# A change to a kernel

A Trainium2 kernel in raw Bass. Each change is traced through the code before it is run; then its result is given, and at the end why.

## The inputs

From the reference program:

~~~python
kernel_name = 'mk_xattn_seq_d4_seqx_r4_0947b1'
~~~

The reference program's inputs, by name, type and shape:

~~~text
x: float32 [4, 512, 256]
ctx_1024: float32 [4, 512, 256]
mask_BxSxS_ik0: int32 [4, 512, 512]
mask_BxSxS2_if1: int32 [4, 512, 512]
mask_BxSxS2_ik0: int32 [4, 512, 512]
L0_xattn_Wq1: float32 [16, 256, 16]
L0_xattn_Wk1: float32 [16, 256, 16]
L0_xattn_Wv1: float32 [16, 256, 16]
L0_xattn_Wq2: float32 [16, 256, 16]
L0_xattn_Wk2: float32 [16, 256, 16]
L0_xattn_Wv2: float32 [16, 256, 16]
L0_xattn_ln1_g: float32 [256]
L0_xattn_ln1_b: float32 [256]
L0_xattn_ln2_g: float32 [256]
L0_xattn_ln2_b: float32 [256]
L0_xattn_ln3_g: float32 [256]
L0_xattn_ln3_b: float32 [256]
L0_xattn_fc1_w: float32 [256, 256]
L0_xattn_fc1_b: float32 [256]
L0_xattn_fc2_w: float32 [256, 256]
L0_xattn_fc2_b: float32 [256]
L1_xattn_norm1_w: float32 [256]
L1_xattn_norm2_w: float32 [256]
L1_xattn_norm3_w: float32 [256]
L1_xattn_sa_wq: float32 [256, 256]
L1_xattn_sa_wk: float32 [256, 256]
L1_xattn_sa_wv: float32 [256, 256]
L1_xattn_sa_wo: float32 [256, 256]
L1_xattn_ca_wq: float32 [256, 256]
L1_xattn_ca_wk: float32 [256, 256]
L1_xattn_ca_wv: float32 [256, 256]
L1_xattn_ca_wo: float32 [256, 256]
L1_xattn_gate_w: float32 [8, 256]
L1_xattn_exp_w1: float32 [8, 1024, 256]
L1_xattn_exp_w2: float32 [8, 256, 1024]
L1_xattn_sh_w1: float32 [1024, 256]
L1_xattn_sh_w2: float32 [256, 1024]
L2_xattn_sa_wq: float32 [256, 256]
L2_xattn_sa_bq: float32 [256]
L2_xattn_sa_wk: float32 [256, 256]
L2_xattn_sa_bk: float32 [256]
L2_xattn_sa_wv: float32 [256, 256]
L2_xattn_sa_bv: float32 [256]
L2_xattn_sa_wo: float32 [256, 256]
L2_xattn_sa_bo: float32 [256]
L2_xattn_ca_wq: float32 [256, 256]
L2_xattn_ca_bq: float32 [256]
L2_xattn_ca_wk: float32 [256, 256]
L2_xattn_ca_bk: float32 [256]
L2_xattn_ca_wv: float32 [256, 256]
L2_xattn_ca_bv: float32 [256]
L2_xattn_ca_wo: float32 [256, 256]
L2_xattn_ca_bo: float32 [256]
L2_xattn_ff_w1: float32 [256, 1024]
L2_xattn_ff_b1: float32 [1024]
L2_xattn_ff_w2: float32 [1024, 256]
L2_xattn_ff_b2: float32 [256]
L2_xattn_ln1_g: float32 [256]
L2_xattn_ln1_b: float32 [256]
L2_xattn_ln2_g: float32 [256]
L2_xattn_ln2_b: float32 [256]
L2_xattn_ln3_g: float32 [256]
L2_xattn_ln3_b: float32 [256]
L3_xattn_Wq: float32 [256, 256]
L3_xattn_bq: float32 [256]
L3_xattn_Wk: float32 [256, 256]
L3_xattn_bk: float32 [256]
L3_xattn_Wv: float32 [256, 256]
L3_xattn_bv: float32 [256]
L3_xattn_gamma: float32 [256]
L3_xattn_beta: float32 [256]
~~~

## The kernel

This version passes the check below. Parts that the changes do not touch are left out, as marked.

~~~python
from contextlib import ExitStack
import concourse.bass as bass
from concourse import mybir
F32 = mybir.dt.float32
F32R = mybir.dt.float32r
BF16 = mybir.dt.bfloat16
I32 = mybir.dt.int32
U32 = mybir.dt.uint32
ALU = mybir.AluOpType
ACT = mybir.ActivationFunctionType
AX = mybir.AxisListType
B, S, D = 4, 512, 256
P = 128
KB = D // P
QT = S // P
NT = B * QT
E, HID = 8, 4 * D
HB = HID // P
SLOTS = 512
G = SLOTS // P
GS = 2 * G
BIG = float(2 ** 66)
WQ, WK, WV, WO, WEND = 0, 256, 512, 768, 1024
SELW = 512 + 64
PARTS = ((0, 0), (1, 0), (0, 1))
ROW_HIGH, ROW_PEN, ROW_LOW = 3, 7, 35
# ... lines 27 to 29 left out
        self.name, self.dk, self.causal, self.mask, self.length = name, dk, causal, mask, length
# ... lines 31 to 34 left out
        self.couples = self.per_group // 2
        self.halves = QT * self.couples
# ... lines 37 to 44 left out
ATT = [
# ... lines 46 to 61 left out
FEED = {"f0": Feed(D // P, masked=True), "moe": Feed(HB, E + 1), "f2": Feed(HB)}
ORDER = ["a0", "a1", "f0", "a2", "a3", "moe", "a4", "a5", "f2", "a6"]
BLOCKS = [["a0", "a1"], ["f0"], ["a2", "a3"], ["moe"], ["a4", "a5"], ["f2"], ["a6"]]
PER_TURN = 2
TURNS = E // PER_TURN
class Signal:
    def __init__(self, sem, per, unit=1, after=None):
        self.sem, self.per, self.unit, self.base = sem, per, unit, {}
# ... lines 70 to 74 left out
    def at(self, st, b, k):
        b, off = b if isinstance(b, tuple) else (b, 0)
        per = self.per.get(st, 0) * self.unit
        return b * per + (self.base[st] + off * per + k * self.unit)
class Tally:
    def __init__(self, sem, unit=1):
        self.sem, self.unit, self.count, self.value = sem, unit, 0, {}
    def mark(self, *key):
        self.count += self.unit
        self.value[key] = self.count
    def at(self, *key):
        return self.sem, self.value.get(key, 0)
# ... lines 87 to 89 left out
def timetable(a):
    h, out = a.halves, []
    step = h // 4
    for qt in range(QT):
# ... lines 94 to 101 stand in the diff
    out += [(2 * h, "cnld", 2, 0), (2 * h, "tokens", 2, 0), (2 * h + 2 * step, "norms", 2, 0),
            (2 * h + 3 * step, "kvld", 2, 0), (3 * h, "x", 2, 0), (3 * h, "x", 2, 1)]
    out += [(3 * h + step, "c", 2, 0), (3 * h + step, "c", 2, 1), (3 * h + 2 * step, "q", 2, 0),
            (3 * h + 3 * step, "k", 2, 0)]
    out += [(0, "wload", 0, 0), (1, "wscale", 0, 0), (2 * h + 3, "rawload", 0, 0)]
    return out
def wanted(work, a, st, b, first):
# ... lines 109 to 114 left out
def schedule(stages, base):
    units = [(st, b) for st in stages for b in range(B)]
    end = base + len(units)
    halves = ATT[int(stages[0][1:])].halves
    couples = halves // QT
    for j in range(4 * base - 6, 4 * end + 2):
# ... lines 121 to 124 left out
        for t, work, ahead, n in timetable(ATT[int(stages[0][1:])]):
            beside.setdefault(t, []).append((work, ahead, n))
        for h in range(halves):
            if there(j):
                yield ("ST", j, h)
            if there(j + 2):
                yield ("S", j + 2, h)
# ... lines 132 to 138 stand in the diff
                k = m + ahead
                if base <= k < end:
                    st, b = units[k - base]
                    if wanted(work, ATT[int(st[1:])], st, b, st == stages[0]):
                        yield (work, k, n)
            kb = h // couples - 1
            if h % couples == 0:
                if kb >= 0 and there(j):
# ... lines 147 to 153 stand in the diff
        return ctx.enter_context(nc.sbuf_tensor(name, shape, dt))
    def sem(name):
        return ctx.enter_context(nc.semaphore(name))
# ... lines 157 to 163 left out
    def tally(name, unit=1):
        return Tally(sem(name), unit)
# ... lines 166 to 168 left out
    wcol = sb("wcol", [P, 2, 6], F32)
# ... lines 170 to 176 left out
    identf = sb("identf", [P, P], F32)
# ... lines 178 to 196 left out
    OB = ctx.enter_context(nc.psum_tensor("outputs", [P, S], F32))
    RING = [SB[n // 2][:, n % 2, :] for n in range(4)]
    OUTS = [RB[0], RB[1], OB, RB[2]]
    c_first = sem("c_first")
    c_const = sem("c_const")
    c_x0 = sem("c_x0")
    c_x = sem("c_x")
# ... lines 204 to 209 stand in the diff
    c_rD = tally("c_rD")
    c_st = tally("c_st")
    c_exp = tally("c_exp")
# ... lines 213 to 219 stand in the diff
    c_squares = tally("c_squares")
    c_sums = tally("c_sums")
    c_normed = tally("c_normed")
    c_cn = tally("c_cn", 16)
    c_cs = tally("c_cs")
    c_kv = tally("c_kv", 16)
    c_mask = tally("c_mask", 16)
    c_maskb = tally("c_maskb")
# ... lines 228 to 267 left out
    def wait_x(eng, st, b):
        before = ORDER[ORDER.index(st) - 1]
# ... lines 270 to 296 left out
    def centre(dve, st, b, qt):
        r = qt % 2
        dve.wait_ge(c_rstd.sem, c_rstd.at(st, b, qt + 1))
        dve.wait_ge(c_xout.sem, c_xout.at(st, b, max(qt - 1, 0)))
        dve.tensor_scalar(xh[:, r, :], y[:, r, :], mv[:, r, 0:1], rstd[:, r, :], ALU.subtract,
                          ALU.mult).then_inc(c_xh.sem, 1)
    def load_expert(sp, st, e):
        f = FEED[st]
        if f.experts == 1:
            sp.dma_start(wcolf[:, 0:f.hb], io[f"{st}col"]).then_inc(c_rawb, 16)
            sp.dma_start(wrowf[:, :, :], io[f"{st}row"]).then_inc(c_rawb, 16)
        src = io[f"{st}w"] if f.experts == 1 else io[f"{st}w"][bass.ds(e, 1), :, :].rearrange("o p n -> (o p) n")
        sp.dma_start(raw[:, 0:f.width], src).then_inc(c_raw, 16)
    def attention_block(mem, stages):
        def sb(name, shape, dt):
            return mem.enter_context(nc.sbuf_tensor(f"{name}_{stages[0]}", shape, dt))
        base = sum(B * len(s) for s in BLOCKS[:BLOCKS.index(stages)] if s[0][0] == "a")
        units = {base + n: unit for n, unit in enumerate((st, b) for st in stages for b in range(B))}
        a0 = att[stages[0]]
        heads, slot, group, couples, halves = a0.heads, a0.slot, a0.per_group, a0.couples, a0.halves
        first, last = stages[0] == ORDER[0], stages[-1] == ORDER[-1]
        length = a0.length
        masked = a0.mask is not None
        number = sum(s[0][0] == "a" for s in BLOCKS[:BLOCKS.index(stages)])
# ... lines 321 to 332 stand in the diff
        o = sb("o", [P, 2, D], F32)
        oTn = sb("oTn", [P, 2, KB, P], F32)
        rinv = sb("rinv", [P, heads, 1], F32)
# ... lines 336 to 339 left out
        if length:
            cn = sb("cn", [P, QT, D], F32)
            amax = sb("amax", [P, 2, QT], F32)
            qz = sb("qz", [P, 2, 32], F32R)
# ... lines 344 to 348 left out
        work = list(schedule(stages, base))
        ring, turns = {}, []
        for kind, j, n in work:
# ... lines 352 to 355 left out
            elif kind in RINGED:
                ring[kind, j, n] = len(turns)
                by = "D" if kind == "V" and att[units[j][0]].bias else RINGED[kind][n]
                turns.append(({"A": c_rA, "D": c_rD}[by], (kind, j, n)))
        for given, key in turns:
            c_ring.mark(*key)
            given.mark(*key)
# ... lines 363 to 369 stand in the diff
                c_exp.mark(j, n)
            if kind == "PV":
                c_pv.mark(j, n)
            if kind == "oT":
# ... lines 374 to 386 stand in the diff
                if a.length:
                    c_keep.mark(j)
                if a.kv == "mctx":
                    c_cs.mark(j)
                if a.rms:
                    c_squares.mark(j)
# ... lines 393 to 406 left out
            if kind == "ln":
# ... lines 408 to 412 left out
                if last and n == QT - 1:
                    c_out.mark(j)
            if kind == "y" and not att[units[j][0]].ln:
                x_done[(*units[j], n)] = c_rD.at("y", j, n)
        def scores_bank(j, h):
            return SB[((j - 4 * base) * halves + h) % 2]
        def halves_before(j, h, n):
            return divmod(j * halves + h - n, halves)
# ... lines 421 to 427 stand in the diff
                k = n % 2
                sp.dma_start(wt[:, k, :, :], io[f"w{n}"]).then_inc(c_w[k], 16)
                sp.dma_start(wcol[:, k, :], io[f"col{n}"]).then_inc(c_w[k], 16)
                sp.dma_start(wrow[:, k, :, :], io[f"row{n}"]).then_inc(c_w[k], 16)
            def same(src, count):
                return src.unsqueeze(1).to_broadcast([src.shape[0], count, src.shape[1]])
            def stack(j):
                m, u = divmod(j, 4)
                blk = u // 2
                done = c_stack[j % 2].sem
                sp.wait_ge(*c_hi.at("k", m, blk))
# ... lines 439 to 468 stand in the diff
                sp.dma_start(identf[:, :], io["identf"]).then_inc(c_first, 16)
                weights(0)
                for dst, name in ((identb, "identb"), (causal, "causal"), (iota, "iota"), (gw, "gw"),
                                  (iota8, "iota8"), (norm3, "norm3")):
# ... lines 473 to 484 stand in the diff
                if kind == "mrows":
                    minimum_rows(j)
                if kind == "kvld":
                    _, b, _, _ = stage_of(j)
                    sp.wait_ge(*c_ring.at("V", j - 1, 1))
                    sp.dma_start(kvT[:, :, :], io["ctxT"][b:b + 1, :, :, :]
                                 .rearrange("o p k n -> (o p) k n")).then_inc(c_kv.sem, 16)
                if kind == "cnld":
                    _, b, _, _ = stage_of(j)
                    sp.wait_ge(*c_ring.at("c", j - 1, 1))
                    sp.dma_start(cn[:, :, :], io["ctx"][b:b + 1, :, :]
                                 .rearrange("o (q p) d -> p (o q) d", p=P)).then_inc(c_cn.sem, 16)
                if kind == "maskld":
                    _, b, a, _ = stage_of(j)
# ... lines 499 to 501 left out
                if kind == "wload":
                    st, b, _, _ = stage_of(j)
                    before = ORDER[ORDER.index(st) - 1]
# ... lines 505 to 508 left out
                if kind == "ln" and last and n == QT - 1:
                    _, b, _, _ = stage_of(j)
# ... lines 511 to 517 left out
        def _(pool):
            def scale(n):
                a, k = ATT[n], n % 2
                wait_weights(pool, n)
                wq = wt[:, k, :, WQ:WK]
                pool.tensor_scalar(wq, wq, -a.dk ** -0.5, None, ALU.mult)
                pool.tensor_scalar(wcol[:, k, 0:KB], wcol[:, k, 0:KB], -a.dk ** -0.5, None, ALU.mult)
                pool.drain()
                pool.sem_inc(c_ready, 1)
            if first:
                for s in (c_xs, c_sq, c_rstd, c_xout):
                    pool.sem_inc(s.sem, s.start)
                for eps, column in eps_of.items():
                    pool.memset(column, eps)
# ... lines 532 to 544 stand in the diff
                    scale(int(st[1:]) + 1)
                if kind == "tokens":
                    st, b, a, _ = stage_of(j)
                    tiles = X[:, b * QT:(b + 1) * QT, :]
                    if a.rms:
                        wait_x(pool, st, b)
                        pool.wait_ge(*c_ring.at("x", j - 1, 1))
                        pool.tensor_tensor(xs[:, :, :], tiles, tiles, ALU.mult).then_inc(c_squares.sem, 1)
                    if a.kv == "mctx":
                        pool.wait_ge(*c_keep.at(j))
                        pool.wait_ge(*c_cn.at(j))
                        pool.tensor_tensor(cn[:, :, :], cn[:, :, :], keep[:, 1, b * QT:(b + 1) * QT].unsqueeze(2)
                                           .to_broadcast([P, QT, D]), ALU.mult).then_inc(c_cs.sem, 1)
                if kind == "norms":
                    st, b, a, _ = stage_of(j)
                    pool.wait_ge(*c_sums.at(j))
                    pool.tensor_tensor(rs4[:, :], ms[:, :], minus_half[:, :], ALU.pow)
                    pool.drain()
# ... lines 563 to 565 left out
                if kind == "maskcv":
                    pool.wait_ge(*c_mask.at(j))
                    pool.wait_ge(*c_rD.at("S", 4 * (j - 2) + 3, halves - 1, 1))
# ... lines 569 to 583 left out
        def _(pe):
            def bank_free(*key):
                n = ring[key]
                if n >= 3:
                    given, before = turns[n - 3]
                    pe.wait_ge(*given.at(*before))
            def key_scores(j, h):
                m, u = divmod(j, 4)
                _, _, a, _ = stage_of(m)
# ... lines 593 to 597 left out
                for e in range(2):
                    rows, g = a.place(u, 2 * p + e)
                    last = pe.matmul(scores_bank(j, h)[:, e, q0:S], K[rows, g, kb * P:(kb + 1) * P],
                                     Q[rows, g, q0:S], start=True, stop=not (a.causal or a.mask is not None))
                if not (a.causal or a.mask is not None):
                    last.then_inc(c_st.sem, 1)
            def key_penalties(j, h):
                m, u = divmod(j, 4)
                _, _, a, _ = stage_of(m)
                kb, _ = divmod(h, couples)
                q0 = a.since(kb)
                if a.mask is not None and u == 0 and h == 0:
                    pe.wait_ge(*c_rA.at("mT", m, QT - 1))
                for e in range(2):
                    out = scores_bank(j, h)[:, e, :]
                    if a.causal:
                        last = pe.matmul(out[:, q0:q0 + P], causal[:, :], identb[:, :], start=False, stop=True)
                    if a.mask is not None:
                        last = pe.matmul(out, identb[:, :], maskT[:, m % 2, kb, :], start=False, stop=True)
                if a.causal or a.mask is not None:
                    last.then_inc(c_st.sem, 1)
            def query_scores(j, n):
                m, u = divmod(j, 4)
                _, _, a, _ = stage_of(m)
                qt, p = divmod(n, couples)
# ... lines 623 to 628 stand in the diff
                    last = pe.matmul(bank("S", j, n, e)[:, 0:w], Q[rows, g, qt * P:(qt + 1) * P],
                                     K[rows, g, 0:w], start=True, stop=not a.causal)
                    if not a.causal:
                        last.then_inc(c_ring.sem, 1)
                if a.causal:
                    for e in range(2):
                        pe.matmul(bank("S", j, n, e)[:, w - P:w], identb[:, :], causal[:, :],
                                  start=False, stop=True).then_inc(c_ring.sem, 1)
            def outputs(j, kb):
                m, u = divmod(j, 4)
                _, _, a, _ = stage_of(m)
                q0 = a.since(kb)
                pe.wait_ge(*c_exp.at(j, (kb + 1) * couples - 1))
                if kb == 0:
                    pe.wait_ge(*c_oT.at(j - 1))
                    if u == 0:
                        given = c_rD if a.bias else c_rA
                        pe.wait_ge(*given.at("V", m, 1))
                for x in range(group):
                    c = (u * group + x) * slot
                    last = pe.matmul(OB[x * slot:(x + 1) * slot, q0:S], V[:, m % 2, kb, c:c + slot],
                                     probT[:, kb % 2, x, q0:S], start=(kb == 0), stop=(kb == QT - 1))
                last.then_inc(c_pv.sem, 1)
            if first:
# ... lines 653 to 660 stand in the diff
                if kind == "exp":
                    key_penalties(j, n)
                if kind == "S":
                    query_scores(j, n)
                if kind == "PV":
                    outputs(j, n)
                if kind not in RINGED:
                    continue
# ... lines 669 to 676 stand in the diff
                    if n == 0:
                        if a.rms:
                            pe.wait_ge(*c_normed.at(j))
                        else:
                            wait_x(pe, st, b)
                    for qt in range(QT):
                        src = xs[:, qt, :] if a.rms else X[:, b * QT + qt, :]
                        last = pe.transpose(out[:, qt * P:(qt + 1) * P], src[:, n * P:(n + 1) * P], identf[:, :])
                if kind == "c":
                    if n == 0:
                        pe.wait_ge(*c_cs.at(j))
                    for qt in range(QT):
                        last = pe.transpose(out[:, qt * P:(qt + 1) * P], cn[:, qt, n * P:(n + 1) * P], identf[:, :])
                if kind in ("q", "k"):
                    if n == 0 and kind == "q":
                        pe.wait_ge(c_ready, int(st[1:]) + 1)
                        pe.wait_ge(*c_rA.at("x", j, 0))
                        pe.wait_ge(*c_rD.at("x", j, 1))
                    if n == 0 and kind == "k" and a.kv == "ctx":
                        pe.wait_ge(*c_kv.at(j))
                    if n == 0 and kind == "k" and a.kv == "mctx":
                        pe.wait_ge(*c_rA.at("c", j, 0))
                        pe.wait_ge(*c_rD.at("c", j, 1))
                    src = xT if kind == "q" or a.kv == "self" else kvT
                    c0 = (WQ if kind == "q" else WK) + n * P
                    for kb in range(KB):
                        last = pe.matmul(out[:, :], wt[:, k, kb, c0:c0 + P], src[:, kb, :],
                                         start=(kb == 0), stop=(kb == KB - 1))
                if kind == "V":
                    src = xT if a.kv == "self" else kvT
                    for e in range(2):
                        t = 2 * n + e
                        for kb in range(KB):
                            last = pe.matmul(out[:, e * D:(e + 1) * D], src[:, kb, t * P:(t + 1) * P],
                                             wt[:, k, kb, WV:WO], start=(kb == 0), stop=(kb == KB - 1))
                if kind == "mT":
                    if n == 0:
                        pe.wait_ge(*c_maskb.at(j))
                    for qt in range(QT):
                        last = pe.matmul(out[:, qt * P:(qt + 1) * P], maskb[:, j % 2, qt, n * P:(n + 1) * P],
                                         identb[:, :], start=True, stop=True)
                if kind == "len":
                    pe.wait_ge(*c_qz.at(j, n))
# ... lines 720 to 726 stand in the diff
                    for g in range(G):
                        last = pe.transpose(out[:, g * P:(g + 1) * P], oT[:, g, n * P:(n + 1) * P], identf[:, :])
                if kind == "ot":
                    pe.wait_ge(*c_rD.at("on", j, n))
                    for kb in range(KB):
                        last = pe.transpose(out[:, kb * P:(kb + 1) * P], o[:, n % 2, kb * P:(kb + 1) * P],
                                            identf[:, :])
                if kind == "y":
                    pe.wait_ge(*c_rA.at("ot", j, n))
                    for kb in range(KB):
                        last = pe.matmul(out[:, 0:D], oTn[:, n % 2, kb, :], wt[:, k, kb, WO:WEND],
                                         start=(kb == 0), stop=(kb == KB - 1))
                last.then_inc(c_ring.sem, 1)
        @block.scalar
        def _(act):
# ... lines 742 to 748 stand in the diff
                    _, _, a, _ = stage_of(m)
                    kb, p = divmod(n, couples)
                    q0 = a.since(kb)
# ... lines 752 to 754 left out
                    act.activation(probT[:, kb % 2, 2 * p:2 * p + 2, q0:S], scores_bank(j, n)[:, :, q0:S], ACT.Exp,
                                   bias=0.0, scale=-1.0).then_inc(c_exp.sem, 1)
                if kind == "oT":
                    m, u = divmod(j, 4)
                    act.wait_ge(*c_pv.at(j, QT - 1))
                    if u == 0:
# ... lines 761 to 771 stand in the diff
                if kind == "x" and n == 0:
                    act.wait_ge(*c_ring.at("x", j, 0))
                    if a.rms:
                        act.wait_ge(c_ready, int(st[1:]) + 1)
                        act.activation(xT[:, 0, :], bank("x", j, 0)[:, :], ACT.Identity, bias=0.0,
                                       scale=wcol[:, k, 4:5]).then_inc(c_rA.sem, 1)
                    else:
                        act.activation(xT[:, 0, :], bank("x", j, 0)[:, :], ACT.Copy).then_inc(c_rA.sem, 1)
                if kind == "c" and n == 0:
# ... lines 781 to 796 stand in the diff
                                   bank("V", j, n)[:, :].rearrange("p (t h s) -> p t h s", t=2, s=a.dk), ACT.Copy)\
                        .then_inc(c_rA.sem, 1)
                if kind == "mT":
                    act.wait_ge(*c_ring.at("mT", j, n))
                    act.activation(maskT[:, j % 2, n, :], bank("mT", j, n)[:, :], ACT.Copy).then_inc(c_rA.sem, 1)
                if kind == "ot":
                    act.wait_ge(*c_ring.at("ot", j, n))
                    act.wait_ge(*c_ring.at("y", j, n - 2))
                    act.activation(oTn[:, n % 2, :, :].rearrange("p k n -> p (k n)"), bank("ot", j, n)[:, 0:D],
                                   ACT.Copy).then_inc(c_rA.sem, 1)
        @block.vector
# ... lines 808 to 815 stand in the diff
                    .then_inc(c_rD.sem, 1)
                dve.drain()
                dve.tensor_reduce(lens[:, 0:1], nz[:, :], AX.X, ALU.add)
                dve.drain()
                dve.reciprocal(lens[:, 1:2], lens[:, 0:1])
                dve.tensor_scalar(nz[:, :], iota[0:8, :], lens[:, 0:1], BIG, ALU.is_ge, ALU.mult)
                dve.drain()
                dve.tensor_scalar(lens[:, 2:3], lens[:, 1:2], 0.0, None, ALU.mult)
                dve.drain()
                if j > base:
                    before = 4 * (j - 1) + 2 * blk + 1
                    dve.wait_ge(*c_stack[before % 2].at(before))
                dve.tensor_scalar(pen[:, blk, :], nz[:, :], lens[:, 2:3], None, ALU.add).then_inc(c_pen.sem, 1)
            def moments_of(j, n):
                r = n % 2
                dve.drain()
                dve.bn_stats(bn[:, r, :], y[:, r, :])
                dve.drain()
                dve.bn_aggr(mv[:, r, :], bn[:, r, :]).then_inc(c_mean.sem, 1)
            if first:
                for s in (c_ss, c_var, c_xh, c_tlow, c_wlow, c_low, c_hD):
                    dve.sem_inc(s.sem, s.start)
                dve.memset(selz[:, :], 0.0)
# ... lines 839 to 848 stand in the diff
                    _, _, a, _ = stage_of(m)
                    qt, p = divmod(n, couples)
                    w = a.width(qt)
# ... lines 852 to 859 stand in the diff
                            least = dve.tensor_reduce(out, sc, AX.X, ALU.min)
                        else:
# ... lines 862 to 873 stand in the diff
                which = int(st[1:])
                if kind == "tokens" and a.length:
                    wait_x(dve, st, b)
                    dve.tensor_reduce(amax[:, which, :], X[:, b * QT:(b + 1) * QT, :], AX.X, ALU.max,
                                      apply_absolute_value=True)
                    dve.drain()
                    dve.tensor_scalar(keep[:, which, b * QT:(b + 1) * QT], amax[:, which, :], 0.0, None,
                                      ALU.is_gt).then_inc(c_keep.sem, 1)
                if kind == "norms":
                    dve.wait_ge(*c_squares.at(j))
                    dve.tensor_reduce(ss[:, :], xs[:, :, :], AX.X, ALU.add)
                    dve.drain()
                    dve.tensor_scalar(ms[:, :], ss[:, :], 1.0 / D, 1e-5, ALU.mult, ALU.add).then_inc(c_sums.sem, 1)
                if kind == "x" and n == 1:
                    dve.wait_ge(*c_ring.at("x", j, 1))
                    if a.rms:
                        dve.wait_ge(c_ready, which + 1)
                        dve.tensor_scalar(xT[:, 1, :], bank("x", j, 1)[:, :], wcol[:, k, 5:6], None,
                                          ALU.mult).then_inc(c_rD.sem, 1)
                    else:
                        dve.tensor_copy(xT[:, 1, :], bank("x", j, 1)[:, :]).then_inc(c_rD.sem, 1)
                if kind == "c" and n == 1:
                    dve.wait_ge(*c_ring.at("c", j, 1))
                    dve.tensor_copy(kvT[:, 1, :], bank("c", j, 1)[:, :]).then_inc(c_rD.sem, 1)
                if kind in ("q", "k"):
                    col = n + (KB if kind == "k" else 0)
                    if n == 0 and kind == "q":
# ... lines 901 to 910 stand in the diff
                                      bank("V", j, n)[:, :].rearrange("p (t h s) -> p t h s", t=2, s=a.dk),
                                      wrow[:, k, 0, :].rearrange("p (h s) -> p h s", s=a.dk).unsqueeze(1)
                                      .to_broadcast([P, 2, heads, a.dk]), ALU.add).then_inc(c_rD.sem, 1)
                if kind == "len":
                    lengths(j, n)
                if kind == "on":
                    view = bank("on", j, n)[:, :].rearrange("p (h s) -> p h s", s=slot)
                    dve.wait_ge(*c_ring.at("on", j, n))
                    dve.reciprocal(rinv[:, :, :], view[:, :, a.dk:a.dk + 1])
                    dve.drain()
                    if a.length:
                        dve.tensor_scalar(rinv[:, :, :], rinv[:, :, :], keep[:, which, b * QT + n:b * QT + n + 1],
                                          None, ALU.mult)
                        dve.drain()
                    if a.wo:
                        dve.wait_ge(*c_ring.at("ot", j, n - 2))
                    dve.tensor_tensor(o[:, n % 2, :].rearrange("p (h s) -> p h s", s=a.dk), view[:, :, 0:a.dk],
                                      rinv[:, :, :].to_broadcast([P, heads, a.dk]), ALU.mult).then_inc(c_rD.sem, 1)
                    if not a.wo:
                        dve.drain()
                        dve.tensor_tensor(y[:, n % 2, :], o[:, n % 2, :], tile(b, n), ALU.add)
                        moments_of(j, n)
                if kind == "y":
                    dve.wait_ge(*c_ring.at("y", j, n))
# ... lines 935 to 948 left out
    def feed_block(mem, stages):
# ... lines 950 to 952 left out
        def sb(name, shape, dt):
            return mem.enter_context(nc.sbuf_tensor(f"{name}_{st}", shape, dt))
# ... lines 955 to 977 left out
        def landed(it, more):
            before = {"f0": 0, "moe": 1, "f2": 1 + FEED["moe"].experts}[st]
            return it * (16 * PER_TURN) + 16 * (before + more + 1)
        @block.sync
        def _(sp):
# ... lines 983 to 988 left out
        def _(pool):
# ... lines 990 to 1006 left out
        def _(pe):
            def turn(it, base, experts):
                total = experts * f.blocks
                for m in range(total + f.ahead):
                    if m < total:
                        slot, unit, n = m // f.blocks, m // f.hb % QT, m % f.hb
                        bank = RING[m % 4]
# ... lines 1014 to 1016 left out
                        for kb in range(KB):
                            for a, c in PARTS:
                                last = pe.matmul(bank, w1(slot, a, kb, n), tokens[:, c, kb, unit * S:(unit + 1) * S],
# ... lines 1020 to 1023 left out
                    if i >= 0:
                        slot, unit, n = i // f.blocks, i // f.hb, i % f.hb
                        pe.wait_ge(c_low.sem, c_low.at(st, it, base + i + 1))
                        for t in range(QT):
                            if n == 0:
                                pe.wait_ge(c_hD.sem, c_hD.at(st, it, max(unit - 1, 0) * QT + (t + 1 if unit else 0)))
                            for a, c in PARTS:
                                last = pe.matmul(OUTS[t][:, 0:D], hidden[:, i % 4, a, t * P:(t + 1) * P],
# ... lines 1032 to 1035 left out
            def logits(b):
# ... lines 1037 to 1039 left out
                for t in range(b * QT, (b + 1) * QT):
                    for kb in range(KB):
                        for a in range(2):
                            last = pe.matmul(OUTS[3][:, t * 2 * E:(t + 1) * 2 * E],
# ... lines 1044 to 1268 left out
    for n, (wq, wk, wv, wo, bq, bk, bv, bo, g, be, nw) in enumerate(ws):
# ... lines 1270 to 1272 left out
    for st, w1, b1, w2, b2, g, be in (
            ("f0", v[L0 + "fc1_w"].T, v[L0 + "fc1_b"], v[L0 + "fc2_w"].T, v[L0 + "fc2_b"],
             v[L0 + "ln3_g"], v[L0 + "ln3_b"]),
            ("f2", v[L2 + "ff_w1"], v[L2 + "ff_b1"], v[L2 + "ff_w2"], v[L2 + "ff_b2"],
             v[L2 + "ln3_g"], v[L2 + "ln3_b"])):
# ... lines 1278 to 1295 left out
        which = column // dk % 4
# ... lines 1297 to 1306 left out
~~~

## The check

Each version is built for the chip and then run in the instruction-level simulator with its race detector on. The run must end, and the outputs must be finite and agree with the reference within bounds. A version can fail by a data race, a semaphore race, a deadlock, NaN or inf, wrong values, a read of memory that it has not written, or a refusal by the build. The simulator fills memory that was never written with NaN and refuses most reads of bytes that still belong to an earlier tile.

## Change 1, to the kernel above

~~~diff
--- before.py
+++ after.py
@@ -94,8 +94,8 @@
         out += [(2 + qt, "on", -1, qt), (3 + qt, "ot", -1, qt), (4 + qt, "y", -1, qt),
                 (qt + (5 if a.wo else 3), "ln", -1, qt)]
     for u in range(QT):
-        out += [(u * h + 1, "oT", 0, u - 1), (u * h + 1, "m", 0, u + 1),
-                (u * h + step, "mrows", 0, u + 1), (u * h + step, "stack", 0, u + 3)]
+        out += [(u * h + 1, "oT", 0, u - 1), (u * h, "stack", 0, u + 3),
+                (u * h, "split", 0, u + 1), (u * h + 1, "m", 0, u + 1), (u * h + 1, "mrows", 0, u + 1)]
     out += [(6, "len", 1, 0), (h + 6, "len", 1, 1), (6, "maskld", 1, 0), (10, "maskcv", 1, 0)]
     out += [(h + 1, "q", 1, 1), (h + 2 * step, "k", 1, 1), (2 * h + 1, "V", 1, 0), (2 * h + 2 * step, "V", 1, 1)]
     out += [(2 * h + n * step, "mT", 1, n) for n in range(QT)]
@@ -132,7 +132,7 @@
             if there(j):
                 yield ("exp", j, h)
             for work, ahead, n in beside.get(u * halves + h, []):
-                if work in ("oT", "stack", "m", "mrows"):
+                if work in ("oT", "stack", "split", "m", "mrows"):
                     if there(4 * m + n):
                         yield (work, 4 * m + n, 0)
                     continue
@@ -147,7 +147,7 @@
                     yield ("PV", j, kb)
                 if kb < 0 and there(j - 1):
                     yield ("PV", j - 1, QT - 1)
-RINGED = {"x": "AD", "c": "AD", "q": "DD", "k": "DD", "V": "AA", "len": "DD", "m": "DD", "on": "DDDD",
+RINGED = {"x": "AD", "c": "AD", "q": "DD", "k": "DD", "V": "AA", "len": "DD", "m": "AA", "on": "DDDD",
           "ot": "AAAA", "y": "DDDD", "mT": "AAAA"}
 def build(nc, io, ctx):
     def sb(name, shape, dt):
@@ -204,6 +204,7 @@
     c_w = [sem("c_weights0"), sem("c_weights1")]
     c_ready = sem("c_ready")
     c_blank = sem("c_blank")
+    c_fixed = sem("c_fixed")
     c_static = sem("c_static")
     c_ring = tally("c_ring")
     c_rA = tally("c_rA")
@@ -213,7 +214,7 @@
     c_pv = tally("c_pv")
     c_oT = tally("c_oT")
     c_hi = tally("c_hi")
-    c_mhi = tally("c_mhi")
+    c_split = tally("c_split")
     c_stack = [tally("c_stack0", 16), tally("c_stack1", 16)]
     c_mrows = [tally("c_mrows0", 16), tally("c_mrows1", 16)]
     c_keep = tally("c_keep")
@@ -321,12 +322,14 @@
         xs = sb("xs", [P, QT, D], F32)
         xT = sb("xT", [P, KB, S], F32)
         kvT = sb("kvT", [P, KB, S], F32)
-        parts = sb("parts", [P, 2, KB, 2, S], F32R)
-        Q = sb("Q", [P, GS, S], F32R)
-        K = sb("K", [P, GS, S], F32R)
-        fixed = sb("fixed", [P, 2, S], F32)
-        negm = sb("negm", [P, 3, 32], F32)
-        mrow = sb("mrow", [P, 2, 2, P], F32R)
+        parts = sb("parts", [P, KB, 4, S], F32R)
+        high, low = {"q": 1, "k": 2}, {"q": 0, "k": 3}
+        stacks = sb("stacks", [P, GS, 2, S], F32R)
+        Q, K = stacks[:, :, 0, :], stacks[:, :, 1, :]
+        fixed = sb("fixed", [32, 2, S], F32)
+        negm = sb("negm", [P, 3, QT, group], F32)
+        mx = sb("mx", [P, 2, QT, 32], F32R)
+        mrow = sb("mrow", [8, 2, S], F32R)
         V = sb("V", [P, 2, QT, SLOTS], F32)
         probT = sb("probT", [P, 2, group, S], F32)
         oT = sb("oT", [P, G, S], F32)
@@ -363,7 +366,7 @@
         def bank(*key):
             return RB[ring[key] % 3]
         def stack_transfers():
-            return 15 if length else 13
+            return 9 if length else 7
         for kind, j, n in work:
             if kind == "exp":
                 c_st.mark(j, n)
@@ -374,13 +377,13 @@
                 c_oT.mark(j)
             if kind in "qk":
                 c_hi.mark(kind, j, n)
-            if kind == "m":
-                c_mhi.mark(j)
+            if kind == "split":
+                c_split.mark(j)
             if kind == "stack":
                 for _ in range(stack_transfers()):
                     c_stack[j % 2].mark(j)
             if kind == "mrows":
-                for _ in range(group):
+                for _ in range(2):
                     c_mrows[j % 2].mark(j)
             if kind == "tokens":
                 a = att[units[j][0]]
@@ -421,7 +424,6 @@
         def stage_of(m):
             st, b = units[m]
             return st, b, att[st], int(st[1:]) % 2
-        blanks = 2 * (number + 1)
         @block.sync
         def _(sp):
             def weights(n):
@@ -439,30 +441,26 @@
                 sp.wait_ge(*c_rD.at("k", m, blk))
                 if j >= 4 * base + 4:
                     sp.wait_ge(*c_st.at(j - 4, halves - 1))
-                for dst, kind, order in ((Q, 0, (0, 1, 0)), (K, 1, (0, 0, 1))):
-                    for n, part in enumerate(order):
-                        for t in range(2):
-                            c = 64 * (u % 2) + 32 * t
-                            sp.dma_start(dst[n:P:4, 2 * u + t, :].bitcast(F32),
-                                         parts[c:c + 32, kind, blk, part, :].bitcast(F32)).then_inc(done, 16)
-                sp.dma_start(Q[ROW_HIGH:P:32, 2 * u:2 * u + 2, :].bitcast(F32),
+                for n, which in enumerate((slice(1, 3), slice(0, 3, 2), slice(1, 4, 2))):
+                    for t in range(2):
+                        c = 64 * (u % 2) + 32 * t
+                        sp.dma_start(stacks[n:P:4, 2 * u + t, :, :].bitcast(F32),
+                                     parts[c:c + 32, blk, which, :].bitcast(F32)).then_inc(done, 16)
+                sp.dma_start(stacks[ROW_HIGH:P:32, 2 * u:2 * u + 2, 0, :].bitcast(F32),
                              same(fixed[0:4, 0, :], 2)).then_inc(done, 16)
                 if length:
                     sp.wait_ge(*c_pen.at(m, blk))
                     for t in range(2):
                         c = 4 * (u % 2) + 2 * t
-                        sp.dma_start(K[ROW_PEN:P:64, 2 * u + t, :].bitcast(F32),
+                        sp.dma_start(stacks[ROW_PEN:P:64, 2 * u + t, 1, :].bitcast(F32),
                                      pen[c:c + 2, blk, :].bitcast(F32)).then_inc(done, 16)
             def minimum_rows(j):
                 u = j % 4
                 done = c_mrows[j % 2].sem
-                sp.wait_ge(*c_rD.at("m", j, 0))
-                sp.wait_ge(*c_mhi.at(j))
-                for part, row in ((0, ROW_HIGH), (1, ROW_LOW)):
-                    for e in range(group // 2 if group == 4 else 1):
-                        dst = Q[row + 64 * e:row + 64 * e + 1, 2 * u:2 * u + 2, :].bitcast(F32)
-                        sp.dma_start(dst.rearrange("p t (q n) -> p (t q) n", q=QT),
-                                     mrow[8 * e:8 * e + 8, j % 2, part, :].bitcast(F32)).then_inc(done, 16)
+                sp.wait_ge(*c_rA.at("m", j, 0))
+                for t in range(2):
+                    sp.dma_start(stacks[ROW_HIGH:P:32, 2 * u + t, 0, :].bitcast(F32),
+                                 mrow[4 * t:4 * t + 4, j % 2, :].bitcast(F32)).then_inc(done, 16)
             if first:
                 tokens = io["x"].rearrange("b (q p) d -> p (b q) d", p=P)
                 sp.dma_start(X[:, 0:QT, :], tokens[:, 0:QT, :]).then_inc(c_x0, 16)
@@ -473,12 +471,14 @@
                     sp.dma_start(dst[(slice(None),) * len(dst.shape)], io[name]).then_inc(c_const, 16)
                 sp.dma_start(X[:, QT:NT, :], tokens[:, QT:NT, :]).then_inc(c_x, 16)
                 weights(1)
-            sp.wait_ge(c_blank, blanks)
-            sp.dma_start(K[ROW_HIGH:P:32, :, :].bitcast(F32),
-                         same(fixed[0:4, 1, :], GS)).then_inc(c_static, 16)
-            sp.dma_start(Q[ROW_PEN:P:64, :, :].bitcast(F32),
+            sp.wait_ge(c_fixed, number + 1)
+            sp.dma_start(stacks[ROW_HIGH:P:4, :, :, :].rearrange("p g a n -> p (g a) n").bitcast(F32),
+                         same(fixed[0:32, 0, :], 2 * GS)).then_inc(c_static, 16)
+            sp.wait_ge(c_static, 48 * number + 16)
+            sp.dma_start(stacks[ROW_HIGH:P:32, :, 1, :].bitcast(F32), same(fixed[0:4, 1, :], GS)).then_inc(c_static, 16)
+            sp.dma_start(stacks[ROW_PEN:P:64, :, 0, :].bitcast(F32),
                          same(fixed[0:2, 1 if length else 0, :], GS)).then_inc(c_static, 16)
-            sp.wait_ge(c_static, 32 * (number + 1))
+            sp.wait_ge(c_static, 48 * (number + 1))
             for kind, j, n in work:
                 if kind == "stack":
                     stack(j)
@@ -532,13 +532,13 @@
                 pool.memset(minus_half[:, :], -0.5)
                 pool.drain()
             pool.memset(fixed[:, 0, :], 0.0)
-            pool.memset(fixed[:, 1, :], 1.0)
+            pool.memset(fixed[:, 1, :], 1.0).then_inc(c_fixed, 1)
+            if first:
+                scale(0)
             pool.memset(V[:, :, :, :], 0.0)
             pool.drain()
             pool.memset(V[:, :, :, :].rearrange("p n t (h s) -> p (n t h) s", s=slot)[:, :, a0.dk:a0.dk + 1], 1.0)\
                 .then_inc(c_blank, 1)
-            if first:
-                scale(0)
             for kind, j, n in work:
                 if kind == "wscale":
                     st, _, _, _ = stage_of(j)
@@ -623,6 +623,8 @@
                 w = a.width(qt)
                 if n == 0:
                     pe.wait_ge(*c_stack[j % 2].at(j))
+                    if j == 0:
+                        pe.wait_ge(c_const, 96)
                 for e in range(2):
                     rows, g = a.place(u, 2 * p + e)
                     bank_free("S", j, n, e)
@@ -653,8 +655,6 @@
                 for s in (c_turned, c_hid, c_h):
                     pe.sem_inc(s.sem, s.start)
                 pe.wait_ge(c_first, 16)
-                pe.wait_ge(c_const, 96)
-            pe.wait_ge(c_static, 32 * (number + 1))
             for kind, j, n in work:
                 if kind == "ST":
                     key_scores(j, n)
@@ -669,8 +669,11 @@
                 bank_free(kind, j, n)
                 out = bank(kind, j, n)
                 if kind == "m":
-                    pe.wait_ge(*c_rD.at("S", j, halves - 1, 1))
-                    pe.transpose(out[0:32, 0:P], negm[:, j % 3, :], identf[:, :]).then_inc(c_ring.sem, 1)
+                    pe.wait_ge(*c_split.at(j))
+                    for qt in range(QT):
+                        last = pe.transpose(out[0:32, qt * P:(qt + 1) * P], mx[:, j % 2, qt, :].bitcast(F32),
+                                            identf[:, :])
+                    last.then_inc(c_ring.sem, 1)
                     continue
                 st, b, a, k = stage_of(j)
                 if kind == "x":
@@ -720,7 +723,7 @@
                     pe.wait_ge(*c_hi.at("k", j, n))
                     pe.wait_ge(*c_rD.at("k", j, n))
                     for part, other in PARTS:
-                        last = pe.matmul(out[0:32, :], qz[:, part, :], parts[:, 1, n, other, :],
+                        last = pe.matmul(out[0:32, :], qz[:, part, :], parts[:, n, (high, low)[other]["k"], :],
                                          start=((part, other) == PARTS[0]), stop=((part, other) == PARTS[-1]))
                 if kind == "on":
                     pe.wait_ge(*c_oT.at(4 * j + 3))
@@ -742,7 +745,6 @@
             if first:
                 for s in (c_thigh, c_whigh, c_high):
                     act.sem_inc(s.sem, s.start)
-            act.wait_ge(c_blank, blanks)
             for kind, j, n in work:
                 if kind == "exp":
                     m, u = divmod(j, 4)
@@ -761,11 +763,9 @@
                         act.wait_ge(*c_ring.at("on", m - 1, QT - 1))
                     act.activation(oT[:, u, :], OB[:, :], ACT.Copy).then_inc(c_oT.sem, 1)
                 if kind == "m":
-                    rows = QT * group
                     act.wait_ge(*c_ring.at("m", j, 0))
                     act.wait_ge(*c_mrows[j % 2].at(j - 2))
-                    act.activation(mrow[0:rows, j % 2, 0, :], bank("m", j, 0)[0:rows, 0:P], ACT.Copy, scale=-1.0)\
-                        .then_inc(c_mhi.sem, 1)
+                    act.activation(mrow[:, j % 2, :], bank("m", j, 0)[0:8, :], ACT.Copy).then_inc(c_rA.sem, 1)
                 if kind not in ("x", "c", "q", "k", "V", "mT", "ot"):
                     continue
                 st, b, a, k = stage_of(j)
@@ -781,16 +781,18 @@
                     act.wait_ge(*c_ring.at("c", j, 0))
                     act.activation(kvT[:, 0, :], bank("c", j, 0)[:, :], ACT.Copy).then_inc(c_rA.sem, 1)
                 if kind in ("q", "k"):
-                    which, col = "qk".index(kind), n + (KB if kind == "k" else 0)
+                    col = n + (KB if kind == "k" else 0)
                     act.wait_ge(*c_ring.at(kind, j, n))
                     if n == 0 and kind == "q":
                         act.wait_ge(c_ready, int(st[1:]) + 1)
                     if j > base:
                         before = 4 * (j - 1) + 2 * n + 1
                         act.wait_ge(*c_stack[before % 2].at(before))
-                    act.activation(parts[:, which, n, 0, :], bank(kind, j, n)[:, :], ACT.Identity,
+                    act.activation(parts[:, n, high[kind], :], bank(kind, j, n)[:, :], ACT.Identity,
                                    bias=wcol[:, k, col:col + 1], scale=1.0).then_inc(c_hi.sem, 1)
                 if kind == "V" and not a.bias:
+                    if j == base and n == 0:
+                        act.wait_ge(c_blank, number + 1)
                     act.wait_ge(*c_ring.at("V", j, n))
                     act.activation(V[:, j % 2, 2 * n:2 * n + 2, :].rearrange("p t (h s) -> p t h s", s=slot)
                                    [:, :, :, 0:a.dk],
@@ -808,8 +810,10 @@
         def _(dve):
             def lengths(j, blk):
                 dve.drain()
+                if j == 0 and blk == 0:
+                    dve.wait_ge(c_const, 96)
                 dve.wait_ge(*c_hi.at("q", j, blk))
-                dve.tensor_tensor(qz[:, :, :], parts[:, 0, blk, :, 0:1].bitcast(F32).to_broadcast([P, 2, 32]),
+                dve.tensor_tensor(qz[:, :, :], parts[:, blk, 1::-1, 0:1].bitcast(F32).to_broadcast([P, 2, 32]),
                                   selz[:, :].unsqueeze(1).to_broadcast([P, 2, 32]), ALU.mult).then_inc(c_qz.sem, 1)
                 dve.wait_ge(*c_ring.at("len", j, blk))
                 dve.tensor_scalar(nz[:, :], bank("len", j, blk)[0:8, :], 0.0, None, ALU.not_equal)\
@@ -839,10 +843,7 @@
                 dve.drain()
                 dve.wait_ge(c_first, 16)
                 dve.tensor_reduce(selz[:, 0:8], identf[:, :].rearrange("p (n d) -> p n d", d=16), AX.X, ALU.add)
-                dve.wait_ge(c_const, 96)
-            dve.memset(negm[:, :, :], 0.0)
-            dve.memset(K[:, :, :].bitcast(F32), 0.0)
-            dve.memset(Q[:, :, :].bitcast(F32), 0.0).then_inc(c_blank, 1)
+            dve.memset(mx[:, :, :, :].bitcast(F32), 0.0)
             for kind, j, n in work:
                 if kind == "S":
                     m, u = divmod(j, 4)
@@ -852,8 +853,7 @@
                     if a.mask is not None and u == 0 and n == 0:
                         dve.wait_ge(*c_maskb.at(m))
                     for e in range(2):
-                        c = (e * couples + p) * QT + qt
-                        out = negm[:, j % 3, c:c + 1]
+                        out = negm[:, j % 3, qt, 2 * p + e:2 * p + e + 1]
                         sc = bank("S", j, n, e)[:, 0:w]
                         dve.wait_ge(*c_ring.at("S", j, n, e))
                         if a.mask is None:
@@ -862,12 +862,15 @@
                             least = dve.tensor_tensor_reduce(sc, sc, maskb[:, m % 2, qt, :], 1.0, BIG * 2, ALU.add,
                                                              ALU.min, out)
                         least.then_inc(c_rD.sem, 1)
-                if kind == "m":
-                    rows = QT * group
-                    dve.wait_ge(*c_mhi.at(j))
-                    dve.scalar_tensor_tensor(out=mrow[0:rows, j % 2, 1, :], in0=bank("m", j, 0)[0:rows, 0:P],
-                                             scalar=-1.0, in1=mrow[0:rows, j % 2, 0, :].bitcast(F32),
-                                             op0=ALU.mult, op1=ALU.subtract).then_inc(c_rD.sem, 1)
+                if kind == "split":
+                    apart = 8 // group
+                    dve.wait_ge(*c_ring.at("m", j - 2, 0))
+                    dve.drain()
+                    dve.tensor_scalar(mx[:, j % 2, :, 0:8:apart], negm[:, j % 3, :, :], -1.0, None, ALU.mult)
+                    dve.drain()
+                    dve.scalar_tensor_tensor(out=mx[:, j % 2, :, 1:8:apart], in0=negm[:, j % 3, :, :], scalar=-1.0,
+                                             in1=mx[:, j % 2, :, 0:8:apart].bitcast(F32), op0=ALU.mult,
+                                             op1=ALU.subtract).then_inc(c_split.sem, 1)
                 if kind not in ("tokens", "norms", "x", "c", "q", "k", "V", "len", "on", "y", "ln"):
                     continue
                 st, b, a, k = stage_of(j)
@@ -901,10 +904,12 @@
                         dve.wait_ge(c_ready, which + 1)
                     dve.wait_ge(*c_hi.at(kind, j, n))
                     dve.scalar_tensor_tensor(
-                        out=parts[:, "qk".index(kind), n, 1, :], in0=bank(kind, j, n)[:, :],
-                        scalar=wcol[:, k, col:col + 1], in1=parts[:, "qk".index(kind), n, 0, :].bitcast(F32),
+                        out=parts[:, n, low[kind], :], in0=bank(kind, j, n)[:, :],
+                        scalar=wcol[:, k, col:col + 1], in1=parts[:, n, high[kind], :].bitcast(F32),
                         op0=ALU.add, op1=ALU.subtract).then_inc(c_rD.sem, 1)
                 if kind == "V" and a.bias:
+                    if j == base and n == 0:
+                        dve.wait_ge(c_blank, number + 1)
                     dve.wait_ge(*c_ring.at("V", j, n))
                     dve.tensor_tensor(V[:, j % 2, 2 * n:2 * n + 2, :].rearrange("p t (h s) -> p t h s", s=slot)
                                       [:, :, :, 0:a.dk],
~~~

### Trace

**Step 1. Hunks in order.**
- `timetable`: `stack` moves from `u*h+step` to `u*h`; `mrows` moves to `u*h+1`; `split` is new at `u*h`. `stack` now comes before `mrows`.
- `schedule`: passes `split` through. `RINGED`: `m` goes from DD to AA.
- New `c_fixed` and `c_split`; `c_mhi` goes.
- Buffers: `parts` [P,KB,4,S], `stacks` [P,GS,2,S] holding Q and K, `fixed` [32,2,S], `negm` reshaped, `mx` new, `mrow` [8,2,S].
- Counts: stack transfers 15/13 become 9/7; mrows `group` becomes 2; `blanks` goes.
- SP: stack, minimum rows and static fill rewritten, `c_static` 48 per block.
- Pool: `c_fixed` on the second memset, `scale(0)` earlier, `c_blank` from Pool only.
- PE: const wait moved to S of j=0, static wait removed, four transposes for `m`, new `parts` index in `len`.
- ACT: start wait removed, `m` writes 8 rows, V waits `c_blank`.
- DVE: const wait moved, big memsets removed, `mx` memset, `split`, V wait.

**Step 2. Row layout.** `slice(1,3)` gives q high, k high; `slice(0,3,2)` gives q low, k high; `slice(1,4,2)` gives q high, k low. The old orders were (0,1,0) and (0,0,1), so the three products agree. Each DMA is 32 partitions by 2 by S on both sides. Rows 0, 1 and 2 modulo 4 are filled for g = 2u+t, all eight. Rows 3 modulo 4 are zeroed by the static DMA (32 rows, 16 slices), then ones land after `sp.wait_ge(c_static, 48 * number + 16)`. Three transfers make 48. No row of `stacks` stays unwritten.

**Step 3. Transfer counts.** A stack issues 6+1=7, and with length 2 more, 9. `minimum_rows` issues 2, marked twice. These match.

**Step 4. Minimum rows.** With group 4, `apart`=2: high in columns 0,2,4,6 and low in 1,3,5,7. `mrow[0:4]` goes to rows 3,35,67,99 of t=0: head 0 high, head 0 low, head 1 high, head 1 low. The old code put head 2p+e at slice p, rows 64e, the same. With group 2, `apart`=4: columns 0,1 for head 0, 4,5 for head 1, the rest zero from the `mx` memset. The sign moves from ACT to DVE's -1.0. Shapes are [P,4,group] on both sides. Values hold.

**Step 5. Order around split.** Window j emits `S(j+2)` and `split(j+1)`, so `negm[(j+1)%3]` is complete. DVE drains before the read and between high and low. `mx` reuse waits `c_ring.at("m", j - 2, 0)`; the transposes wait `c_split`; `mrow` reuse waits `c_mrows[j % 2].at(j - 2)`. ACT's `m` increments `c_rA`, as AA declares. PE frees the ring bank by that value. Each wait in this chain points to earlier work, so no cycle here.

**Step 6. Removed waits.** Does PE read `stacks` before the static fill? SP waits `c_static` at 48*(number+1) before any stack, and PE waits on the stack, so this closes. `c_const`: PE waits before S of job 0, and the mask transposes at 2h come after S(0,0) in the work list. DVE waits in `lengths` at j=0. V ones: the engine writing the first V waits `c_blank`, and PE waits on that engine's V. `c_fixed` rides on the second Pool memset; each core runs its shares in order and completion needs all eight cores, so both halves are written.

**Step 7. Operands.** `parts[:, blk, 1::-1, 0:1]` picks 1 then 0, high then low, right for `qz`. Whether the builder takes a negative step in the free dimension is not shown. ACT and DVE read PSUM; GPSIMD does not touch it.

**Step 8. The semaphore of the stacks.** Jobs j and j+2 share `c_stack[j % 2]`. What keeps stack(j+2) from being issued while stack(j) is in flight? For j+2 >= 4*base+4 it is `sp.wait_ge(*c_st.at(j - 4, halves - 1))`: stack(j+2) waits ST(j-2, last), which PE issues after S(j,0), and that waited for stack(j). Closed for steady state.

For the first four jobs of a block that wait is skipped. Take base=0.
- Stack(0): 4m+u+3=0 gives window -3, t=h.
- Stack(1): window -2, t=2h.
- Stack(2): window -1, t=3h.
- Stack(3): window 0, t=0.
- Minimum rows of job 0: window -1, now t=3h+1.

Before the change, mrows(0) and stack(2) both sat at 3h+step, with `mrows` first in the list. SP waited there for `m(0)`, which needs every S(0), and S(0,0) waits for stack(0). Thus stack(2) was issued only after stack(0) had landed and PE had passed its wait.

Now stack(2) comes first. Its waits are `c_hi.at("k", 0, 1)` and `c_rD.at("k", 0, 1)`. k(0,1) is emitted at h+2*step in window -3, before S(0,0) in window -2. ACT's guard `if j > base` does not apply at j=base. Stack(1) waits only on k(0,0), and the length penalty, if any, also precedes S(0).

**Step 9. Does another SP item close it?** Between stack(0) and stack(2), `cnld` for job 1 waits on c(0,1), from window -5. `maskld` sits at t=6, window -4. `kvld` for unit 1 waits V(0,1), which PE issues after S(0,0), but it exists only for context attention. `rawload` and `wload` with ahead 0 are outside the block there. For a self-attention first stage nothing remains. Which stage has which kind is in omitted lines, though the length and mctx paths also get no such wait.

**Step 10. Consequence.** PE waits `c_stack[0] >= 112` (7 transfers) for job 0, while the 7 increments of stack(2) on the same semaphore are ordered neither after stack(0)'s completion nor after that wait. The Trainium skill's DMA page warns of this: two DMAs in flight on one semaphore let the later one's early completions fill the count. Stack(1) and stack(3) stay ordered, since mrows(0) lies between them and follows S(1,0) in PE's queue.

**Step 11. Weighing.** Arithmetic, counts, space and bank release trace clean. The fault is the lost ordering between stack(4*base) and stack(4*base+2), present in the first attention block unless its first stage reads `ctx`. Actual timing would probably give right values, but the race detector should report a wait that different increments can meet. The remaining doubt is the omitted stage table, and how strictly the detector treats increments that arrive late in practice. The forecast is a semaphore race on `c_stack0`.

Verdict before the run: it fails with a semaphore race (chance of passing: 30 in 100).

### Result

The version failed with a semaphore race.

~~~text
SemaphoreRace: SP (I-99) increments semaphore 119:c_stack0 from 144 to 160 and is not ordered after PE (I-939)'s wait for it >= 144, which can be met by SP (I-75) (incremented it to 16), SP (I-76) (incremented it to 32), SP (I-77) (incremented it to 48), SP (I-78) (incremented it to 64), SP (I-79) (incremented it to 80), SP (I-80) (incremented it to 96), SP (I-81) (incremented it to 112), SP (I-83) (incremented it to 128), SP (I-84) (incremented it to 144) and also by SP (I-76) (incremented it to 32), SP (I-77) (incremented it to 48), SP (I-78) (incremented it to 64), SP (I-79) (incremented it to 80), SP (I-80) (incremented it to 96), SP (I-81) (incremented it to 112), SP (I-83) (incremented it to 128), SP (I-84) (incremented it to 144) and this update: on hardware the wait may pass after either.
~~~

## Trying a fix

Steps 8 to 10 found it. I-99 opens `stack(2)`, taking `c_stack0` from 144 to 160; I-939 is PE's wait for `stack(0)`. 144 is nine transfers, so this block has `length`, not step 10's 112. Waiting for `stack(j - 2)` to land orders every reuse.

~~~diff
--- before.py
+++ after.py
@@ -438,4 +438,5 @@
                 blk = u // 2
                 done = c_stack[j % 2].sem
+                sp.wait_ge(*c_stack[j % 2].at(j - 2))
                 sp.wait_ge(*c_hi.at("k", m, blk))
                 sp.wait_ge(*c_rD.at("k", m, blk))
~~~

SP now starts a stack only after all increments of the previous stack on that semaphore, so none can stand in for a counted one, whether PE, ACT or DVE waits. The wait names SP's own earlier transfers, hence no cycle; for the first two jobs the tally gives 0. No count or space changes. `c_mrows` is already ordered through ACT's wait on `j - 2`. The remaining risk is a later fault that this stop hid. Chance of passing: 80 in 100.

The patched version passed the check.

The pass confirms the cause; the patched version was not run on a chip. The patch cures the fault: SP starts `stack(j)` only once every counted increment of `stack(j - 2)` has landed. It gives up the overlap of the third stack of a block with the first. From the fifth job on, the `c_st` wait already implies this order. By reading alone (not run), a wait on `c_ring.at("S", j - 2, 0, 0)` at the same place would also do, since it orders `stack(j)` after PE's wait for `stack(j - 2)`.

## Why change 1 failed

An increment that a wait did not count is safe when it is ordered after the wait or after the increments that the wait counted. stack(2) was ordered after neither. The rule agrees with the Trainium skill's DMA page. Before the change, SP's wait for m(0) in `minimum_rows(0)` stood ahead of stack(2) and ordered it after PE's wait. A chip could otherwise let PE read rows of `stacks` that have not landed (not run).

The trace in hindsight. The forecast was right. Step 8 decided it. Step 10 is false in "`c_stack[0] >= 112` (7 transfers)" and "the 7 increments of stack(2)": the first block has `length`, so the wait is for 144 and each stack has 9 transfers, the larger count of step 3. Step 9 depended on the left-out stage table; the result settles that no context wait closed the gap. It also settles step 11's doubt on the detector's strictness. Step 7's doubt is settled too: the build took `1::-1`, which the patched version keeps.

To carry over. When a DMA issue is moved ahead of another item in one queue, check which waits of that item ordered it after the consumer's wait on a shared semaphore, or after the increments which that wait counts, especially in the first jobs where the steady-state guard is skipped.
